# A change to a kernel

A Trainium2 kernel in raw Bass. Each change is traced through the code before it is run; then its result is given, and at the end why.

## The inputs

From the reference program:

~~~python
kernel_name = 'mk_adaln_d1_jaxref_r8_cb290e'
_drawn_inputs = setup_inputs
def setup_inputs(seed: int=0):
    np.random.seed(seed)
    _w = jnp.asarray
    def _L0_attn_setup():
        import jax, jax.numpy as jnp
        import numpy as np
        B, T, DM = (1, 1024, 128)
        DS, DC, EXP = (16, 4, 2)
        DI = DM * EXP
        key = jax.random.key(seed)
        ks = jax.random.split(key, 6)
        sc = lambda k, shape, s: jax.random.normal(k, shape, jnp.float32) * s
        return {'x': jax.random.normal(ks[0], (B, T, DM), jnp.float32), 'W_in': sc(ks[1], (DM, 2 * DI), 0.02), 'conv_w': sc(ks[2], (DI, 1, DC), 0.2), 'conv_b': jnp.zeros((DI,), jnp.float32), 'W_x': sc(ks[3], (DI, 2 * DS + 1), 0.02), 'A_log': jnp.log(jnp.arange(1, DS + 1, dtype=jnp.float32)), 'D': jnp.ones((DI,), jnp.float32), 'W_out': sc(ks[4], (DI, DM), 0.02)}
    _L0_attn_in = _L0_attn_setup()
    def _L0_ffn_setup():
        import jax, jax.numpy as jnp
        import numpy as np
        B, S, D = (4, 256, 128)
        E = 8
        TOPK = 2
        I = 938
        def _swiglu(x, gate_up, down):
            h = jnp.einsum('bsd,fd->bsf', x, gate_up)
            g, u = jnp.split(h, 2, axis=-1)
            return jnp.einsum('bsi,di->bsd', jax.nn.silu(g) * u, down)
        key = jax.random.key(seed)
        ks = jax.random.split(key, 6)
        scale = 1.0 / np.sqrt(D)
        return {'hidden_states': jax.random.normal(ks[0], (B, S, D), dtype=jnp.float32), 'gate_weight': jax.random.normal(ks[1], (E, D), dtype=jnp.float32) * scale, 'shared_gate_up': jax.random.normal(ks[2], (2 * I, D), dtype=jnp.float32) * scale, 'shared_down': jax.random.normal(ks[3], (D, I), dtype=jnp.float32) * (1.0 / np.sqrt(I)), 'experts_gate_up': jax.random.normal(ks[4], (E, 2 * I, D), dtype=jnp.float32) * scale, 'experts_down': jax.random.normal(ks[5], (E, D, I), dtype=jnp.float32) * (1.0 / np.sqrt(I))}
    _L0_ffn_in = _L0_ffn_setup()
    _L0_c = _w((lambda *s: np.random.randn(*s).astype(np.float32) * 0.05)(16, 128))
    _L0_wmod = _w((lambda *s: np.random.randn(*s).astype(np.float32) * 0.05)(128, 6 * 128) * 128 ** (-0.5))
    _d = {'L0_attn_x': _L0_attn_in['x'], 'L0_attn_W_in': _L0_attn_in['W_in'], 'L0_attn_conv_w': _L0_attn_in['conv_w'], 'L0_attn_conv_b': _L0_attn_in['conv_b'], 'L0_attn_W_x': _L0_attn_in['W_x'], 'L0_attn_A_log': _L0_attn_in['A_log'], 'L0_attn_D': _L0_attn_in['D'], 'L0_attn_W_out': _L0_attn_in['W_out'], 'L0_ffn_gate_weight': _L0_ffn_in['gate_weight'], 'L0_ffn_shared_gate_up': _L0_ffn_in['shared_gate_up'], 'L0_ffn_shared_down': _L0_ffn_in['shared_down'], 'L0_ffn_experts_gate_up': _L0_ffn_in['experts_gate_up'], 'L0_ffn_experts_down': _L0_ffn_in['experts_down'], 'L0_c': _L0_c, 'L0_wmod': _L0_wmod}
    _x0 = _d['L0_attn_x']
    _d['L0_attn_x'] = jax.random.normal(jax.random.fold_in(jax.random.key(seed), 1), (16, 256, 128), dtype=_x0.dtype)
    del _x0
    return _d
def setup_inputs(seed=0):
    import zlib
    import numpy as np
    out = dict(_drawn_inputs(seed))
    spreads = {'L0_attn_conv_b': (0.0, 0.1), 'L0_attn_D': (1.0, 0.2)}
    factors = {}
    for name, (base, spread) in spreads.items():
        noise = np.random.default_rng([zlib.crc32(name.encode()), seed]).standard_normal(out[name].shape)
        drawn = base * np.exp(spread * noise) if base else spread * noise
        out[name] = jnp.asarray(drawn.astype(out[name].dtype))
    for name, factor in factors.items():
        out[name] = (out[name] * factor).astype(out[name].dtype)
    return out
~~~

## The kernel

This version passes the check below. Parts that the changes do not touch are left out, as marked.

~~~python
from contextlib import ExitStack
import numpy as np
import concourse.bass as bass
from concourse import mybir
F32 = mybir.dt.float32
F32R = mybir.dt.float32r
I32 = mybir.dt.int32
U32 = mybir.dt.uint32
ALU = mybir.AluOpType
ACT = mybir.ActivationFunctionType
AX = mybir.AxisListType
P = 128
SEQS = 16
SEQ = 256
TOKENS = SEQS * SEQ
CH = TOKENS // P
G = 8
GC = CH // G
GS = SEQS // G
GT = GC * P
DI = 2 * P
NS = 16
XD = 2 * NS + 1
TAPS = 4
# ... lines 25 to 27 left out
E = 8
FF = 938
FC = 8
FL = FF - (FC - 1) * P
WC = 3 * FC * P
TILE = 512
TR = TILE // P
REGION = TOKENS + TILE
ROW = P + 2
# ... lines 37 to 39 left out
CONST = ("ident", "below7", "above7", "lvl6", "lvl5", "lvl4", "later16", "upto16", "before", "ones")
def constants():
# ... lines 42 to 47 left out
    mats = [u == t, u > t, u <= t, span(64), span(32), span(16), same & (u > t), same & (u >= t), u < t, u >= 0]
# ... lines 49 to 53 left out
    for want in (1, 0):
        cols = [np.full((P, 1), par == want) for par in (0, 1)]
        for half in LEVELS[1:]:
            for b in range(P // (2 * half)):
                cols.append((u // (2 * half) == b) & ((u // half) % 2 == want))
        roles.append(np.concatenate(cols, 1))
    expert = np.arange(E)[None, :] + 0 * u
    seg = np.tile(np.arange(GC) > 0, E)[None, :] & (u >= 0)
    many = np.arange(E)[None, :] * TILE + 0 * u
    small = np.concatenate([upto, equal, block, *roles, seg, E - expert, expert * REGION, many], 1)
    big = np.concatenate([np.broadcast_to(m, (P, P)) for m in mats], 1)
    token = (np.arange(CH)[None, :, None] * P + np.arange(P)[:, None, None]) * 2 + np.arange(2)[None, None, :]
    return (np.ascontiguousarray(big, np.float32), np.ascontiguousarray(small, np.float32),
            np.ascontiguousarray(token, np.float32))
SMALL = {}
_at = 0
for _name, _n in (("upto", BLK), ("equal", BLK), ("block", NB), ("upper", 9), ("lower", 9), ("seg", E * GC),
                  ("rev", E), ("region", E), ("many", E)):
# ... lines 72 to 78 stand in the diff
        def sb(name, shape, dt=F32):
            return ctx.enter_context(nc.sbuf_tensor(name, shape, dt))
        def sem(name):
            return ctx.enter_context(nc.semaphore(name))
        mods_dram = nc.dram_tensor("mods_dram", (SEQS, 4, P), F32, kind="Internal").ap()
        sorted_dram = nc.dram_tensor("sorted_dram", (E * REGION, ROW), F32, kind="Internal").ap()
        result_dram = nc.dram_tensor("result_dram", (2 * TOKENS, P), F32, kind="Internal").ap()
        mats = sb("mats", [P, len(CONST), P])
        M = {n: mats[:, i, :] for i, n in enumerate(CONST)}
        small = sb("small", [P, NSMALL])
        S = {n: small[:, o:o + k] for n, (o, k) in SMALL.items()}
        token2 = sb("token2", [P, CH, 2])
        w_in = sb("w_in", [P, 4, P])
        w_out = sb("w_out", [P, 2, P])
        w_x = sb("w_x", [P, 2, XD])
        cols = sb("cols", [P, 2, TAPS + 2])
        a_log = sb("a_log", [P, NS])
        a_neg = sb("a_neg", [P, NS])
# ... lines 97 to 100 left out
        sc_t = sb("sc_t", [P, SEQS])
        shift_a = sb("shift_a", [P, SEQS])
        scale_a = sb("scale_a", [P, SEQS])
# ... lines 104 to 109 left out
        X = sb("X", [P, CH, P])
# ... lines 111 to 159 left out
        plan = sb("plan", [P, 3, E], I32)
        cmp = sb("cmp", [P, E, E])
        pad = sb("pad", [P, TR, ROW])
        xh = sb("xh", [P, TILE], F32R)
        xl = sb("xl", [P, TILE], F32R)
        stage = sb("stage", [P, WC])
        w_hi = [sb(f"w_hi{i}", [P, WC], F32R) for i in range(2)]
        w_lo = [sb(f"w_lo{i}", [P, WC], F32R) for i in range(2)]
        sg = sb("sg", [P, 3, TILE])
        prod = sb("prod", [P, 3, TILE])
        ah = sb("ah", [P, 3, TILE], F32R)
        al = sb("al", [P, 3, TILE], F32R)
        y_sb = sb("y_sb", [P, TILE])
        gated = sb("gated", [P, TILE])
# ... lines 174 to 178 left out
        fin = [stage[:, k * GC * 2 * P:(k + 1) * GC * 2 * P] for k in range(3)]
        fin += [v[:].rearrange("p h t -> p (h t)") for v in (acc, xsT, sz, xs_tok, yT)]
        fin = [v.rearrange("p (j k d) -> p j k d", j=GC, k=2) for v in fin]
        PS = ctx.enter_context(nc.psum_tensor("PS", [P, 8, 512], F32))
        NARROW = {"gate": (5,), "up": (6,), "down": 7, "turn": 5}
        WIDE = {"gate": (0, 1, 2), "up": (3, 4, 5), "down": 6, "turn": 7}
        X_BANK = (0, 1, 1, 0)
        COUNTS = PS[:, 1, 0:2 * E]
        LAST_COUNTS = PS[:, 7, 0:2 * E]
        def bank(kind, where, c=0):
            b = where[kind]
# ... lines 190 to 196 stand in the diff
            cg_done levels_in pairs_in levels_exp pairs_exp pq_ready pqT_done pqT_ready cg_used pairs_ready
            m_done mT_ready mo_ready y_done y_ready o_done var_b eps_b rstd_b shift_b nx_b h2_ready h2_both h2T_done
            xh_ready xl_ready logits_done lg_ready soft_in soft_out picked_ready counts_done counts_read
            rows_ready sorted_out dve_chain raw_in split_hi split_done  piece_hi piece_done gate_done up_done silu_done prod_done
            ah_ready al_ready al_late down_done y_bank_done y_sb_ready yt_done y_out gated_free tile_in xt_done rh_ready
            rl_ready aux_read aux_moved results_out plan_ready pads_out final_added final_gated final_sum final_ready_dve final_ready_pool
            out_done gb_in""".split()
        names += [f"final_in{g}" for g in range(G)]
        s = {n: sem("s_" + n) for n in names}
        block = ctx.enter_context(nc.Block())
# ... lines 207 to 212 stand in the diff
        def tile_count(engine, e):
            return engine.value_load(plan[0:1, 0, bass.ds(e, 1)], min_val=1, max_val=MAX_TILES)
        def tiles_of(engine, e):
            tiles = tile_count(engine, e)
            first = engine.value_load(plan[0:1, 1, bass.ds(e, 1)], min_val=0, max_val=MAX_FIRST)
            return tiles, first
        @block.sync
        def _(sp):
            def load_raw(x):
                gu = a["w_gu"][bass.ds(x, 1)].rearrange("o d f -> (o d) f")
                dn = a["w_dn"][bass.ds(x, 1)].rearrange("o f d -> (o f) d")
                last = FC - 1
                sp.dma_start(stage[:, 0:FF], gu[:, 0:FF]).then_inc(s["raw_in"], 16)
                sp.dma_start(stage[:, FC * P:FC * P + FF], gu[:, FF:2 * FF]).then_inc(s["raw_in"], 16)
                sp.dma_start(stage[:, 2 * FC * P:2 * FC * P + last * P].rearrange("p (c d) -> p c d", d=P),
                             dn[0:last * P, :].rearrange("(c p) d -> p c d", p=P)).then_inc(s["raw_in"], 16)
                sp.dma_start(stage[0:FL, 2 * FC * P + last * P:WC], dn[last * P:FF, :]).then_inc(s["raw_in"], 16)
            x_view = a["x"].rearrange("(c p) d -> p c d", p=P)
            def load_x(c0, n):
# ... lines 232 to 249 stand in the diff
            sp.dma_start(mods_dram, mod_rows[:]).then_inc(s["mods_out"], 16)
            sp.wait_ge(s["stage_clear"], 1)
            load_raw(0)
            sp.wait_ge(s["mods_out"], 16)
            def load_tab(g):
                sp.dma_start(tab[:], mods_dram[bass.ds(g * GS, GS), 0:3, :].unsqueeze(0).to_broadcast(
                    [P, GS, 3, P])).then_inc(s["tab_in"], 16)
            def load_tab_g(g):
                sp.dma_start(tab_g[:], mods_dram[bass.ds(g * GS, GS), 3, :].unsqueeze(0).to_broadcast(
# ... lines 259 to 261 left out
            sp.dma_start(gb_all[:], mods_dram[:, 3, :].unsqueeze(0).to_broadcast([P, SEQS, P])).then_inc(s["gb_in"], 16)
            sp.wait_ge(s["split_done"], 1)
            load_raw(1)
            with sp.Fori(1, G) as g:
                sp.wait_ge(s["tab_free"], g)
# ... lines 267 to 296 stand in the diff
            out_view = a["out"].rearrange("(c p) d -> p c d", p=P)
            for g in range(G):
                sp.dma_start(fin[g], res[:, g * GC:(g + 1) * GC]).then_inc(s[f"final_in{g}"], 16)
            for q in range(G // 2):
                sp.wait_ge(s["final_ready_dve"], q + 1)
                apart(sp)
                sp.wait_ge(s["final_ready_pool"], q + 1)
                sp.dma_start(out_view[:, q * 2 * GC:(q + 1) * 2 * GC, :], X[:, q * 2 * GC:(q + 1) * 2 * GC, :]).then_inc(
                    s["out_done"], 16)
            sp.wait_ge(s["tile_in"], 16 * (count + 1))
            apart(sp)
            sp.wait_ge(s["out_done"], 16 * G // 2)
        @block.gpsimd
        def _(pool):
            V = nc.gpsimd
            def split_hi(x, buf):
                pool.wait_ge(s["raw_in"], 16 * NRAW * (x + 1))
                apart(pool)
                V.tensor_tensor(w_hi[buf][:], stage[:], M["ones"][:, 0:1].to_broadcast([P, WC]), ALU.mult).then_inc(
                    s["split_hi"], 1)
            def split_lo(x, buf):
                pool.wait_ge(s["split_hi"], x + 1)
                V.tensor_tensor(w_lo[buf][:], stage[:], w_hi[buf][:].bitcast(F32), ALU.subtract).then_inc(
                    s["split_done"], 1)
            def split_piece(g):
                n = WC // (G - 2)
                at = bass.ds((g - 1) * n, n)
                pool.wait_ge(s["raw_in"], 16 * NRAW * 2)
# ... lines 325 to 328 left out
                V.tensor_tensor(w_lo[1][:, at], stage[:, at], w_hi[1][:, at].bitcast(F32), ALU.subtract).then_inc(
                    s["piece_done"], 1)
            def low(I, c):
                pool.wait_ge(s["ah_ready"], I * FC + c + 1)
                V.tensor_tensor(al[:, c % 3, :], prod[:, c % 3, :], ah[:, c % 3, :].bitcast(F32),
                                ALU.subtract).then_inc(s["al_late"], 1)
            def head_root(step, c0, n):
                at = slice(c0, c0 + n)
                pool.wait_ge(s["var_a"], step)
                apart(pool)
                V.tensor_scalar_add(rstd_a[:, at], mv_a[:, at, 1], EPS).then_inc(s["eps_a"], 1)
                pool.wait_ge(s["eps_a"], step)
                V.tensor_tensor(rstd_a[:, at], rstd_a[:, at], minus_half[:, at], ALU.pow).then_inc(s["rstd_a"], 1)
                pool.wait_ge(s["rstd_a"], step)
                V.tensor_tensor(shift_n[:, at], rstd_a[:, at], away_a[:, at], ALU.mult).then_inc(s["shift_a"], 1)
# ... lines 344 to 351 left out
            def expand_c(g):
                full = [P, GC, BLK, NS]
                pool.wait_ge(s["dbc_ready"], g + 1)
                V.tensor_tensor(c_exp[:], dbc[:, :, 1 + NS:XD].unsqueeze(2).to_broadcast(full),
                                S["equal"].unsqueeze(1).unsqueeze(3).to_broadcast(full), ALU.mult).then_inc(
                    s["cexp_ready"], 1)
            def pairs_by_b(g):
                for k in range(2):
                    j0, j1 = k * GC // 2, (k + 1) * GC // 2
                    pool.wait_ge(s["cg_used"], 2 * g + k + 1)
                    V.tensor_tensor(pair[:, j0:j1], pair[:, j0:j1],
                                    dB[:, j0:j1].unsqueeze(2).to_broadcast([P, GC // 2, BLK, NS]),
                                    ALU.mult).then_inc(s["pairs_ready"], 1)
            def sort_rows(g, k):
                if k == 0:
                    pool.wait_ge(s["rows_ready"], g + 1)
                    apart(pool)
                for j in range(GC):
                    pool.indirect_dma_start(
                        out=sorted_dram, out_offset=bass.IndirectOffsetOnAxis(
                            ap=slot[:, k, j:j + 1].bitcast(U32), axis=0),
                        in_=h2[:, k, j, :], in_offset=None, bounds_check=E * REGION - 1,
                        oob_is_err=False).then_inc(s["sorted_out"], 16)
            def add_shared(g):
                pool.wait_ge(s["y_out"], g + 1)
# ... lines 377 to 382 stand in the diff
            pool.wait_ge(s["setup_mem"], 1)
# ... lines 384 to 400 stand in the diff
                    sort_rows(g - 1, 0)
                    sort_rows(g - 1, 1)
                    low(g - 1, 4)
                inverse_root(g)
                if prev:
                    low(g - 1, 5)
                if head:
                    expand_c(g + 1)
                if prev:
                    low(g - 1, 6)
                    low(g - 1, 7)
                    add_shared(g - 1)
# ... lines 413 to 423 stand in the diff
            pool.wait_ge(s["plan_ready"], 1)
            def results(i):
                pool.wait_ge(s["y_out"], SHARED + 1 + i)
                apart(pool)
                for r in range(TR):
                    pool.indirect_dma_start(
                        out=result_dram, out_offset=bass.IndirectOffsetOnAxis(
                            ap=aux_d[:, r:r + 1].bitcast(U32), axis=0),
                        in_=y_rows[:, r, :], in_offset=None, bounds_check=2 * TOKENS - 1,
                        oob_is_err=False).then_inc(s["results_out"], 16)
            def expert(e, buf, more):
                tiles, first = tiles_of(pool, e)
                if more:
                    pool.wait_ge(s["y_bank_done"], SHARED + first)
                    split_hi(e + 2, 1 - buf)
                    split_lo(e + 2, 1 - buf)
                with pool.Fori(0, tiles) as t:
                    results(first + t + 1)
            results(0)
            with pool.Fori(0, E // 2 - 1) as k:
# ... lines 444 to 460 left out
        def _(pe):
            def mm(out, lhsT, rhs, start=True, stop=True, **k):
                return nc.tensor.matmul(out, lhsT, rhs, start=start, stop=stop, **k)
# ... lines 464 to 520 left out
            def project_in(g, m, tailed):
# ... lines 522 to 527 left out
                mm(PS[:, X_BANK[m], :], w_in[:, m, :], hT[:]).then_inc(s["xz_done"], 1)
# ... lines 529 to 535 left out
            def turn_xs(g, first):
                if not first:
                    pe.wait_ge(s["y_ready"], 2 * g)
                for j in range(GC):
                    for h in range(2):
                        c0 = (j % 2) * DI + h * P
# ... lines 542 to 550 left out
            def sum_spans(g):
# ... lines 552 to 557 left out
                mm(PS[:, 2, 320:320 + GC * BLK], M["later16"], dl_upto[:].rearrange("p j a -> p (j a)")).then_inc(
# ... lines 559 to 592 left out
            def turn_h2(g, more):
                pe.wait_ge(s["h2_ready"], g + 1)
                if more:
# ... lines 596 to 599 left out
            def route(g):
                pe.wait_ge(s["xh_ready"], g + 1)
                pe.wait_ge(s["xl_ready"], g + 1)
                for j in range(GC):
                    o = PS[:, 1, j * E:(j + 1) * E]
                    mm(o, xl[:, j * P:(j + 1) * P], gate_hi[:], True, False)
                    mm(o, xh[:, j * P:(j + 1) * P], gate_lo[:], False, False)
                    last = mm(o, xh[:, j * P:(j + 1) * P], gate_hi[:], False, True)
                last.then_inc(s["logits_done"], 1)
            def count_picks(g, counts):
                pe.wait_ge(s["picked_ready"], g + 1)
                mm(counts[:, 0:E], M["before"], ranks[:, :, GC - 1])
                mm(counts[:, E:2 * E], M["ones"], ranks[:, :, GC - 1]).then_inc(s["counts_done"], 1)
            pe.wait_ge(s["c_in"], 32)
# ... lines 614 to 625 stand in the diff
            gather_c(0)
            def body(g, prev, head):
                if prev:
# ... lines 629 to 642 left out
                if prev:
                    count_picks(g - 1, COUNTS)
# ... lines 645 to 690 left out
            body(0, False, True)
            pe.wait_ge(s["split_done"], 1)
            apart(pe)
            with pe.Fori(1, G - 1) as g:
                body(g, True, True)
# ... lines 696 to 708 stand in the diff
            turn_result(G - 1, WIDE)
            def turn_tile(i):
# ... lines 711 to 717 left out
            def tile_body(buf, i):
                I = SHARED + i
                pe.wait_ge(s["rh_ready"], i + 1)
                for c in range(FC):
                    gate_up(buf, I, c, WIDE, (s["rl_ready"], i + 1) if c == 0 else None)
                    if c == 1:
                        turn_result(I - 1, WIDE)
                    if c >= 2:
                        down(buf, I, c - 2, WIDE)
# ... lines 727 to 730 left out
            def expert(e, buf, first=None):
                if first is None:
                    tiles, first = tiles_of(pe, e)
                else:
                    tiles = tile_count(pe, e)
                pe.wait_ge(s["split_done"], e + 2)
                apart(pe)
                with pe.Fori(0, tiles) as t:
                    tile_body(buf, first + t)
                return first + tiles
            with pe.Fori(0, E // 2 - 1) as k:
                expert(2 * k + 1, 0, expert(2 * k, 1))
            count = expert(E - 1, 0, expert(E - 2, 1))
            pe.wait_ge(s["rl_ready"], count + 1)
            turn_result(SHARED + count - 1, WIDE)
        @block.scalar
        def _(act):
            A = nc.scalar
            def silu(I, c, where):
                act.wait_ge(s["gate_done"], I * FC + c + 1)
                if where is NARROW and c >= 3:
                    act.wait_ge(s["prod_done"], I * FC + c - 2)
                A.activation(sg[:, c % 3, :], bank("gate", where, c), ACT.Silu).then_inc(s["silu_done"], 1)
            def high(I, c, where):
                act.wait_ge(s["prod_done"], I * FC + c + 1)
                if where is NARROW and c >= 3:
                    act.wait_ge(s["down_done"], I * (FC - 3) + c - 2)
                A.copy(ah[:, c % 3, :], product_in(where, c)).then_inc(s["ah_ready"], 1)
            def keep_result(I, where):
                act.wait_ge(s["y_bank_done"], I + 1)
                A.copy(y_sb[:], bank("down", where)).then_inc(s["y_sb_ready"], 1)
# ... lines 762 to 768 left out
            def last_tap(g, h):
                act.wait_ge(s["xz_done"], 4 * g + h + 1)
                src = PS[:, X_BANK[h], :]
                A.copy(xcp[:, h, :, TAPS - 1:], src.rearrange("p (q t) -> p q t", q=GS))
                A.activation(acc[:, h, :], src, ACT.Identity, bias=cols[:, h, TAPS:TAPS + 1],
                             scale=cols[:, h, TAPS - 1:TAPS]).then_inc(s["tap_ready"], 1)
            def silu_z(g, h, first=False):
# ... lines 776 to 778 left out
                A.activation(sz[:, h, :], PS[:, X_BANK[2 + h], :], ACT.Silu).then_inc(s["sz_ready"], 1)
            def silu_x(g, h, first=False):
# ... lines 781 to 783 left out
                A.activation(xsT[:, h, :], acc[:, h, :], ACT.Silu).then_inc(s["xs_ready"], 1)
            def softplus(g):
                act.wait_ge(s["nabs_ready"], g + 1)
                A.activation(sp1[:], sp0[:], ACT.Exp).then_inc(s["exp1_done"], 1)
                act.wait_ge(s["exp1_done"], g + 1)
                A.activation(sp2[:], sp1[:], ACT.Ln, bias=1.0).then_inc(s["soft_ready"], 1)
            def keep_xs(g):
                for k in range(2):
                    act.wait_ge(s["xst_done"], 2 * g + k + 1)
                    A.copy(xs_tok[:, 2 * k:2 * k + 2, :].rearrange("p j d -> p (j d)"), PS[:, 3 + k, :]).then_inc(
                        s["xst_ready"], 1)
            def level_decays(g):
                act.wait_ge(s["levels_in"], g + 1)
                A.activation(lev[:], lev[:], ACT.Exp).then_inc(s["levels_exp"], 1)
            def pair_decays(g):
                for k in range(2):
                    act.wait_ge(s["pairs_in"], 2 * g + k + 1)
                    v = pair[:, 2 * k:2 * k + 2].rearrange("p j a n -> p (j a n)")
                    A.activation(v, v, ACT.Exp).then_inc(s["pairs_exp"], 1)
            def keep_factors(g):
                for k in range(2):
                    act.wait_ge(s["pqT_done"], 2 * g + k + 1)
                    A.copy(pqT[:, k].rearrange("p j t -> p (j t)"), PS[:, 3 + k, :]).then_inc(s["pqT_ready"], 1)
            def keep_next(g):
                act.wait_ge(s["m_done"], g + 1)
                A.copy(mT[:, :, 1, :], PS[:, 2, 0:GS * P].rearrange("p (q t) -> p q t", q=GS)).then_inc(
                    s["mo_ready"], 1)
            def keep_h2(g, first):
# ... lines 812 to 814 left out
                A.copy(xh[:], PS[:, 0, :]).then_inc(s["xh_ready"], 1)
            def copy_h2(g):
                act.wait_ge(s["h2_ready"], g + 1)
                A.copy(h2[:, 1, :, 0:P], h2[:, 0, :, 0:P]).then_inc(s["h2_both"], 1)
            def head_norm(g, seen):
                act.wait_ge(s["shift_a"], seen)
                for j in range(GC):
                    c = bass.ds(g * GC + j, 1)
                    last = A.activation(nx_a[:, j, :], X[:, c, :].rearrange("p o d -> p (o d)"), ACT.Identity,
                                        bias=shift_n[:, c], scale=rstd_a[:, c])
                last.then_inc(s["nx_ready"], 1)
            def tail_norm(g):
                act.wait_ge(s["shift_b"], g + 1)
                for j in range(GC):
                    c = bass.ds(g * GC + j, 1)
                    last = A.activation(nx_b[:, j, :], X[:, c, :].rearrange("p o d -> p (o d)"), ACT.Identity,
                                        bias=shift_b[:, j:j + 1], scale=rstd_b[:, j:j + 1])
                last.then_inc(s["nx_b"], 1)
            def exp_and_ln():
                A.preload_act_table_set("natural_log_exp_and_others")
# ... lines 835 to 846 stand in the diff
            silu_z(0, 1, True)
# ... lines 848 to 861 stand in the diff
                if prev:
                    silu(g - 1, 0, NARROW)
# ... lines 864 to 866 left out
                if prev:
                    silu(g - 1, 1, NARROW)
                    copy_h2(g - 1)
                    silu(g - 1, 2, NARROW)
# ... lines 871 to 876 stand in the diff
                    last_tap(g + 1, 0)
                if prev:
                    silu(g - 1, 4, NARROW)
                    high(g - 1, 1, NARROW)
                if head:
                    last_tap(g + 1, 1)
                if prev:
                    high(g - 1, 2, NARROW)
                    silu(g - 1, 5, NARROW)
                    silu(g - 1, 6, NARROW)
# ... lines 887 to 889 left out
                if prev:
                    high(g - 1, 3, NARROW)
                    high(g - 1, 4, NARROW)
# ... lines 893 to 895 left out
                if prev:
                    silu(g - 1, 7, NARROW)
                    high(g - 1, 5, NARROW)
# ... lines 899 to 902 left out
                if prev:
                    high(g - 1, 6, NARROW)
                if head:
                    keep_xs(g + 1)
                if prev:
                    high(g - 1, 7, NARROW)
# ... lines 909 to 914 left out
            body(0, False, True)
            with act.Fori(1, G - 1) as g:
# ... lines 917 to 926 stand in the diff
                act.wait_ge(s["xt_done"], i + 1)
                A.copy(xh[:], PS[:, 7, :]).then_inc(s["rh_ready"], 1)
                act.wait_ge(s["aux_moved"], i + 1)
                A.copy(aux_next[:], xin[:, :, P:P + 2]).then_inc(s["aux_read"], 1)
            def move_aux(i):
                act.wait_ge(s["results_out"], 64 * (i + 1))
                act.wait_ge(s["aux_read"], i + 2)
                A.copy(aux_w[:], aux_next[:, :, 0])
                A.copy(aux_d[:], aux_next[:, :, 1]).then_inc(s["aux_moved"], 1)
            split_tile(0)
            with act.Fori(0, E) as e:
                tiles, first = tiles_of(act, e)
                with act.Fori(0, tiles) as t:
                    i = first + t
                    silu(SHARED + i, 0, WIDE)
                    for c in range(FC):
                        if c + 1 < FC:
                            silu(SHARED + i, c + 1, WIDE)
                        high(SHARED + i, c, WIDE)
# ... lines 946 to 950 left out
        def _(dve):
# ... lines 952 to 964 left out
            def moments(src, n, stats, mv, away, done):
# ... lines 966 to 973 left out
                V.tensor_scalar_mul(away, mv[:, :, 0], -1.0).then_inc(done, 1)
            def product(I, c, where):
                dve.wait_ge(s["silu_done"], I * FC + c + 1)
                dve.wait_ge(s["up_done"], I * FC + c + 1)
                if where is NARROW and 3 <= c < CUT + 3:
                    dve.wait_ge(s["al_ready"], I * CUT + c - 2)
                elif where is NARROW and c >= CUT + 3:
                    dve.wait_ge(s["al_late"], I * (FC - CUT) + c - CUT - 2)
                V.tensor_tensor(product_in(where, c), bank("up", where, c), sg[:, c % 3, :], ALU.mult).then_inc(
                    s["prod_done"], 1)
            def low(I, c, where):
                dve.wait_ge(s["ah_ready"], I * FC + c + 1)
                V.tensor_tensor(al[:, c % 3, :], product_in(where, c), ah[:, c % 3, :].bitcast(F32),
                                ALU.subtract).then_inc(s["al_ready"], 1)
            def head_moments(c0, n):
                at = slice(c0, c0 + n)
                moments(lambda j: X[:, c0 + j, :], n, stats_a[:, at, :], mv_a[:, at, :], away_a[:, at], s["var_a"])
# ... lines 991 to 1070 left out
            def residual(g):
# ... lines 1072 to 1074 left out
                xg = X[:, bass.ds(g * GC, GC), :]
# ... lines 1076 to 1080 left out
            def second_norm(g, first):
# ... lines 1082 to 1084 left out
                if not first:
                    dve.wait_ge(s["sorted_out"], 16 * 2 * GC * g)
                V.tensor_tensor(by_seq(h2[:, 0, :, 0:P]), by_seq(nx_b[:]), bc(tab[:, :, 1:2, :], seq),
                                ALU.add).then_inc(s["h2_ready"], 1)
# ... lines 1089 to 1094 stand in the diff
            def take_logits(g):
                dve.wait_ge(s["logits_done"], g + 1)
                V.tensor_copy(lg[:].rearrange("p j e -> p (j e)"), PS[:, 1, 0:GC * E]).then_inc(s["lg_ready"], 1)
                dve.wait_ge(s["lg_ready"], g + 1)
            ge = [P, GC, E]
            def pick(g):
                rev = bc(S["rev"].unsqueeze(1), ge)
                for k in range(2):
                    src = lg if k == 0 else r2
                    link(V.tensor_reduce(top[:, k, :], src[:], AX.X, ALU.max))
                    if k == 0:
                        V.tensor_tensor(ex[:], lg[:], bc(top[:, 0, :].unsqueeze(2), ge), ALU.subtract).then_inc(
                            s["soft_in"], 1)
                    link(V.tensor_tensor(r1[:], src[:], bc(top[:, k, :].unsqueeze(2), ge), ALU.is_equal))
                    link(V.tensor_tensor(r1[:], r1[:], rev, ALU.mult))
                    link(V.tensor_reduce(top[:, 2, :], r1[:], AX.X, ALU.max))
# ... lines 1111 to 1117 left out
            def weights(g):
                dve.wait_ge(s["soft_out"], g + 1)
                link(V.tensor_reduce(top[:, 3, :], ex[:], AX.X, ALU.add))
                V.reciprocal(top[:, 4, :], top[:, 3, :])
                link(V.tensor_tensor(r1[:], ex[:], oh[:, 1], ALU.mult))
                link(V.tensor_reduce(top[:, 5, :], r1[:], AX.X, ALU.add))
                link(V.tensor_tensor(top[:, 5, :], top[:, 5, :], top[:, 4, :], ALU.mult))
                link(V.scalar_tensor_tensor(top[:, 6, :], top[:, 4, :], 1e-8, top[:, 5, :], ALU.add, ALU.add))
                link(V.reciprocal(top[:, 7, :], top[:, 6, :]))
            def place(g, counts):
# ... lines 1128 to 1134 left out
                for k in range(2):
                    V.tensor_tensor(h2[:, k, :, P], top[:, 4 + k, :], top[:, 7, :], ALU.mult)
                    V.tensor_copy(h2[:, k, :, P + 1],
                                  token2[:, bass.ds(g * GC, GC), k:k + 1].rearrange("p j o -> p (j o)"))
                    last = V.tensor_tensor(oh[:, k], oh[:, k], ranks[:].rearrange("p e j -> p j e"), ALU.mult)
                link(last)
                link(V.tensor_reduce(top[:, 8:10, :], oh[:], AX.X, ALU.add))
                V.tensor_copy(slot[:], top[:, 8:10, :]).then_inc(s["rows_ready"], 1)
            def gate_shared(g, where):
# ... lines 1144 to 1147 left out
                V.tensor_tensor(gated[:].rearrange("p (q k d) -> p q k d", q=GS, k=2),
                                bank("turn", where).rearrange("p (q k d) -> p q k d", q=GS, k=2),
                                bc(tab_g[:].unsqueeze(2), seq), ALU.mult).then_inc(s["y_out"], 1)
                dve.wait_ge(s["y_out"], g + 1)
                apart(dve)
                V.engine_nop().then_inc(s["tab_g_free"], 1)
            dve.wait_ge(s["x_in"], 16)
# ... lines 1155 to 1162 stand in the diff
            link(V.tensor_copy(mod_rows[:, 3, :], rows[:, 3, :]))
            for k, m in enumerate((0, 3)):
                V.tensor_scalar(mod_tmp[:, k, :], mod_rows[:, m, :], 0.0, 2.0, ALU.is_ge, ALU.mult)
# ... lines 1166 to 1171 left out
            last.then_inc(s["mods_rows"], 1)
            dve.wait_ge(s["consts_in"], 16 * NCONST)
            V.tensor_copy(base[:], S["region"])
            link(V.tensor_copy(gate_hi[:], gate_w[:]))
            link(V.tensor_tensor(gate_lo[:], gate_w[:], gate_hi[:].bitcast(F32), ALU.subtract))
# ... lines 1177 to 1196 stand in the diff
                    pick(g - 1)
                sum_pairs(g)
                if prev:
                    product(g - 1, 1, NARROW)
                spread_pairs(g)
                add_pairs(g)
                if prev:
                    weights(g - 1)
                    place(g - 1, COUNTS)
                    product(g - 1, 2, NARROW)
                    low(g - 1, 0, NARROW)
# ... lines 1208 to 1224 stand in the diff
                    take_dbc(g + 1)
                if prev:
                    low(g - 1, 3, NARROW)
                if head:
                    negate_step(g + 1)
                if prev:
                    product(g - 1, 6, NARROW)
# ... lines 1232 to 1234 left out
                if prev:
                    product(g - 1, 7, NARROW)
# ... lines 1237 to 1247 left out
            body(0, False, True)
            before = chain["n"]
            with dve.Fori(1, G - 1) as g:
                chain["base"], chain["n"] = (g - 1) * PER_BODY + before, 0
                body(g, True, True)
                assert chain["n"] == PER_BODY, chain["n"]
            chain["base"], chain["n"] = (G - 2) * PER_BODY + before, 0
            body(G - 1, True, False)
# ... lines 1256 to 1263 stand in the diff
            link(V.tensor_tensor(cmp[:], bc(plan_f[:, 3, :].unsqueeze(2), [P, E, E]),
                                 bc(S["many"].unsqueeze(1), [P, E, E]), ALU.is_gt))
            link(V.tensor_reduce(plan_f[:, 0, :], cmp[:], AX.X, ALU.add))
            link(V.tensor_scalar(plan_f[:, 0, :], plan_f[:, 0, :], 1.0, None, ALU.max))
            link(V.tensor_tensor_scan(plan_f[:, 1, :], M["ones"][:, 0:E], plan_f[:, 0, :], 0.0, ALU.mult, ALU.add))
            link(V.tensor_tensor(plan_f[:, 1, :], plan_f[:, 1, :], plan_f[:, 0, :], ALU.subtract))
# ... lines 1270 to 1277 stand in the diff
                dve.wait_ge(s["rh_ready"], i + 1)
                V.tensor_tensor(xl[:], PS[:, 7, :], xh[:].bitcast(F32), ALU.subtract).then_inc(s["rl_ready"], 1)
# ... lines 1280 to 1286 left out
            with dve.Fori(0, E) as e:
                tiles, first = tiles_of(dve, e)
                with dve.Fori(0, tiles) as t:
                    i = first + t
                    product(SHARED + i, 0, WIDE)
                    for c in range(FC):
                        if c == 2:
                            give_rows(i)
                        if c + 1 < FC:
                            product(SHARED + i, c + 1, WIDE)
# ... lines 1297 to 1302 left out
            for step in range(G + 2):
                if step < G:
                    dve.wait_ge(s[f"final_in{step}"], 16)
# ... lines 1306 to 1322 left out
def kernel(L0_attn_x, L0_attn_W_in, L0_attn_conv_w, L0_attn_conv_b, L0_attn_W_x, L0_attn_A_log, L0_attn_D,
# ... lines 1324 to 1328 left out
    big, small, token = constants()
# ... lines 1330 to 1352 left out
~~~

## The check

Each version is built for the chip and then run in the instruction-level simulator with its race detector on. The run must end, and the outputs must be finite and agree with the reference within bounds. A version can fail by a data race, a semaphore race, a deadlock, NaN or inf, wrong values, a read of memory that it has not written, or a refusal by the build. The simulator fills memory that was never written with NaN and refuses most reads of bytes that still belong to an earlier tile.

## Change 1, to the kernel above

~~~diff
--- before.py
+++ after.py
@@ -72,7 +72,7 @@
     SMALL[_name] = (_at, _n)
     _at += _n
 NSMALL = _at
-NCONST = 9
+NCONST = 6
 def adaln_block(nc, a):
     ctx = ExitStack()
     with ctx:
@@ -190,7 +190,7 @@
             return PS[:, b if isinstance(b, int) else b[c % len(b)], :]
         def product_in(where, c):
             return prod[:, c % 3, :] if where is NARROW else bank("up", where, c)
-        names = """passed consts_in x_in c_in setup_mem stage_clear silu_c mods_pe mods_rows mods_out a_neg_ready
+        names = """passed first_in consts_in x_in c_in setup_mem stage_clear silu_c mods_pe mods_cols mods_rows mods_out a_neg_ready
             tab_in tab_free tab_g_in tab_g_free
             var_a eps_a rstd_a shift_a nx_ready nxT_done hT_ready xz_done tap_ready conv_done sz_ready xs_ready
             dbc_done dbc_ready xst_done xst_ready nabs_ready exp1_done soft_ready delta_ready cexp_ready spans_done
@@ -207,6 +207,8 @@
         def apart(engine):
             engine.sem_inc(s["passed"], 1)
         CUT = FC // 2
+        NFIRST = 3
+        EARLY = 14
         NRAW = 4
         MAX_TILES = TOKENS // TILE
         MAX_FIRST = 2 * TOKENS // TILE + E
@@ -232,18 +234,19 @@
                 sp.dma_start(X[:, c0:c0 + n, :], x_view[:, c0:c0 + n, :]).then_inc(s["x_in"], 16)
             def const(dst, src):
                 sp.dma_start(dst, src).then_inc(s["consts_in"], 16)
+            def first(dst, src):
+                sp.dma_start(dst, src).then_inc(s["first_in"], 16)
             load_x(0, GC)
-            sp.wait_ge(s["x_in"], 16)
             sp.dma_start(c_t[:], a["c_t"]).then_inc(s["c_in"], 16)
             sp.dma_start(stage[:, 0:6 * P], a["L0_wmod"]).then_inc(s["c_in"], 16)
-            const(mats[:].rearrange("p m t -> p (m t)"), a["big"])
-            const(w_in[:].rearrange("p m t -> p (m t)"), a["L0_attn_W_in"])
-            const(cols[:], a["cols"].rearrange("(h p) d -> p h d", p=P))
+            first(mats[:].rearrange("p m t -> p (m t)"), a["big"])
+            first(w_in[:].rearrange("p m t -> p (m t)"), a["L0_attn_W_in"])
+            first(cols[:], a["cols"].rearrange("(h p) d -> p h d", p=P))
+            const(w_x[:], a["L0_attn_W_x"].rearrange("(h p) d -> p h d", p=P))
+            const(a_log[:], a["a_log"].to_broadcast([P, NS]))
             const(small[:], a["small"])
             const(token2[:], a["token"])
             const(w_out[:], a["L0_attn_W_out"].rearrange("(h p) d -> p h d", p=P))
-            const(w_x[:], a["L0_attn_W_x"].rearrange("(h p) d -> p h d", p=P))
-            const(a_log[:], a["a_log"].to_broadcast([P, NS]))
             const(gate_w[:], a["gate_t"])
             load_x(GC, CH - GC)
             sp.wait_ge(s["mods_rows"], 1)
@@ -267,30 +270,36 @@
                 load_tab(g)
                 sp.wait_ge(s["tab_g_free"], g)
                 load_tab_g(g)
+            def pad_rows(e):
+                row = sp.value_load(plan[0:1, 2, bass.ds(e, 1)], min_val=0, max_val=(E - 1) * REGION + TOKENS)
+                sp.dma_start(sorted_dram[bass.ds(row, TILE)].rearrange("(p r) d -> p (r d)", p=P),
+                             pad[:].rearrange("p r d -> p (r d)")).then_inc(s["pads_out"], 16)
+            sp.wait_ge(s["split_done"], 2)
+            load_raw(2)
             sp.wait_ge(s["plan_ready"], 1)
             sp.wait_ge(s["setup_mem"], 2)
-            for e in range(E):
-                row = sp.value_load(plan[0:1, 2, e:e + 1], min_val=e * REGION, max_val=e * REGION + TOKENS)
-                sp.dma_start(sorted_dram[bass.ds(row, TILE)].rearrange("(p r) d -> p (r d)", p=P),
-                             pad[:].rearrange("p r d -> p (r d)")).then_inc(s["pads_out"], 16)
-            sp.wait_ge(s["pads_out"], 16 * E)
+            pad_rows(0)
             sp.wait_ge(s["sorted_out"], 16 * 2 * CH)
             def load_tile(row, i):
                 sp.wait_ge(s["aux_read"], i + 1)
                 sp.dma_start(xin[:].rearrange("p r d -> p (r d)"),
                              sorted_dram[bass.ds(row, TILE)].rearrange("(p r) d -> p (r d)", p=P)).then_inc(
                     s["tile_in"], 16)
-            def expert(e, more):
+            def expert(e, raw, more):
                 tiles, first = tiles_of(sp, e)
-                if more:
+                if raw:
                     sp.wait_ge(s["split_done"], e + 2)
                     load_raw(e + 2)
+                if more:
+                    pad_rows(e + 1)
+                sp.wait_ge(s["pads_out"], 16 * (e + 1))
                 with sp.Fori(0, tiles) as t:
                     load_tile(e * REGION + t * TILE, first + t)
                 return first + tiles
-            with sp.Fori(0, E - 1) as e:
-                expert(e, True)
-            count = expert(E - 1, False)
+            expert(0, False, True)
+            with sp.Fori(1, E - 1) as e:
+                expert(e, True, True)
+            count = expert(E - 1, False, False)
             load_tile(0, count)
             sp.wait_ge(s["results_out"], 64 * (count + 1))
             res = result_dram.rearrange("(c p k) d -> p c k d", p=P, k=2)
@@ -377,6 +386,9 @@
                 x = X[:, bass.ds(g * GC, GC), :].rearrange("p j d -> p (j d)")
                 V.tensor_tensor(x, x, gated[:], ALU.add).then_inc(s["gated_free"], 1)
             V.memset(minus_half[:], -0.5)
+            V.memset(stage[:, FF:FC * P], 0.0)
+            V.memset(stage[:, FC * P + FF:2 * FC * P], 0.0)
+            V.memset(stage[:, (3 * FC - 1) * P:WC], 0.0).then_inc(s["stage_clear"], 1)
             V.memset(gated[:], 0.0).then_inc(s["gated_free"], 1)
             V.memset(pad[:], 0.0).then_inc(s["setup_mem"], 1)
             V.memset(xcp[:, :, :, 0:TAPS - 1], 0.0)
@@ -384,17 +396,13 @@
             V.memset(pad[:, :, P + 1:P + 2], float(NOWHERE)).then_inc(s["setup_mem"], 1)
             pool.wait_ge(s["setup_mem"], 2)
             head_root(1, 0, GC)
-            pool.wait_ge(s["mods_pe"], 1)
-            V.memset(stage[:], 0.0).then_inc(s["stage_clear"], 1)
             pool.wait_ge(s["consts_in"], 16 * NCONST)
-            head_root(2, GC, GC)
             expand_c(0)
-            split_hi(0, 0)
-            head_root(3, 2 * GC, CH - 2 * GC)
+            head_root(2, GC, EARLY)
             def body(g, prev, head):
                 pairs_by_b(g)
                 if not prev:
-                    split_lo(0, 0)
+                    head_root(3, GC + EARLY, CH - GC - EARLY)
                 if prev and head:
                     split_piece(g)
                 if prev:
@@ -413,11 +421,11 @@
             body(0, False, True)
             with pool.Fori(1, G - 1) as g:
                 body(g, True, True)
-            body(G - 1, True, False)
             pool.wait_ge(s["piece_done"], G - 2)
             apart(pool)
             pool.sem_inc(s["split_hi"], 1)
             pool.sem_inc(s["split_done"], 1)
+            body(G - 1, True, False)
             sort_rows(G - 1, 0)
             sort_rows(G - 1, 1)
             add_shared(G - 1)
@@ -614,12 +622,12 @@
             pe.wait_ge(s["silu_c"], 1)
             mm(PS[:, 2, 0:SEQS], stage[:, 0:P], sc_t[:])
             mm(PS[:, 2, SEQS:2 * SEQS], stage[:, P:2 * P], sc_t[:])
-            mm(PS[0:SEQS, 1, :], sc_t[:], stage[:, 2 * P:6 * P]).then_inc(s["mods_pe"], 1)
-            pe.wait_ge(s["consts_in"], 16 * NCONST)
+            mm(PS[0:SEQS, 6, :], sc_t[:], stage[:, 2 * P:6 * P]).then_inc(s["mods_pe"], 1)
+            pe.wait_ge(s["first_in"], 16 * NFIRST)
             turn_x(0, True, False)
-            pe.wait_ge(s["mods_rows"], 1)
             for m in range(4):
                 project_in(0, m, False)
+            pe.wait_ge(s["consts_in"], 16 * NCONST)
             project_x(0)
             turn_xs(0, True)
             sum_spans(0)
@@ -696,13 +704,13 @@
             body(G - 1, True, False)
             route(G - 1)
             for c in range(FC + 2):
-                if c == 1:
-                    pe.wait_ge(s["lg_ready"], G)
-                    count_picks(G - 1, LAST_COUNTS)
                 if c == 2:
                     pe.wait_ge(s["y_out"], G - 1)
                 if c < FC:
                     gate_up(0, G - 1, c, WIDE)
+                if c == 2:
+                    pe.wait_ge(s["lg_ready"], G)
+                    count_picks(G - 1, LAST_COUNTS)
                 if c >= 2:
                     down(0, G - 1, c - 2, WIDE)
             pe.wait_ge(s["counts_read"], G)
@@ -835,12 +843,15 @@
             def router_exp(g):
                 act.wait_ge(s["soft_in"], g + 1)
                 A.activation(ex[:], ex[:], ACT.Exp).then_inc(s["soft_out"], 1)
+            def split_high():
+                act.wait_ge(s["raw_in"], 16 * NRAW)
+                A.copy(w_hi[0][:], stage[:]).then_inc(s["split_hi"], 1)
             act.wait_ge(s["c_in"], 32)
             A.activation(sc_t[:], c_t[:], ACT.Silu).then_inc(s["silu_c"], 1)
-            act.wait_ge(s["consts_in"], 16 * NCONST)
             head_norm(0, 1)
-            act.wait_ge(s["mods_rows"], 1)
+            act.wait_ge(s["mods_cols"], 1)
             modulate(0)
+            act.wait_ge(s["first_in"], 16 * NFIRST)
             last_tap(0, 0)
             last_tap(0, 1)
             silu_z(0, 0, True)
@@ -848,14 +859,12 @@
             silu_x(0, 0, True)
             silu_x(0, 1, True)
             exp_and_ln()
+            act.wait_ge(s["consts_in"], 16 * NCONST)
             A.activation(a_neg[:], a_log[:], ACT.Exp).then_inc(s["a_neg_ready"], 1)
             softplus(0)
             keep_xs(0)
             level_decays(0)
             pair_decays(0)
-            def step(I, c, where):
-                silu(I, c, where)
-                high(I, c, where)
             def body(g, prev, head):
                 if head:
                     head_norm(g + 1, 3 if prev else 2)
@@ -871,6 +880,8 @@
                     router_exp(g - 1)
                     high(g - 1, 0, NARROW)
                 keep_next(g)
+                if not prev:
+                    split_high()
                 if prev:
                     silu(g - 1, 3, NARROW)
                 if head:
@@ -917,10 +928,13 @@
                 body(g, True, True)
             body(G - 1, True, False)
             copy_h2(G - 1)
+            silu(G - 1, 0, WIDE)
             for c in range(FC):
-                if c == 1:
+                if c + 1 < FC:
+                    silu(G - 1, c + 1, WIDE)
+                if c == 0:
                     router_exp(G - 1)
-                step(G - 1, c, WIDE)
+                high(G - 1, c, WIDE)
             keep_result(G - 1, WIDE)
             act.wait_ge(s["plan_ready"], 1)
             def split_tile(i):
@@ -1089,6 +1103,14 @@
                 dve.wait_ge(s["h2_ready"], g + 1)
                 apart(dve)
                 V.engine_nop().then_inc(s["tab_free"], 1)
+            def split_low(k):
+                n = WC // 3
+                at = slice(k * n, (k + 1) * n)
+                if k == 0:
+                    dve.wait_ge(s["split_hi"], 1)
+                last = V.tensor_tensor(w_lo[0][:, at], stage[:, at], w_hi[0][:, at].bitcast(F32), ALU.subtract)
+                if k == 2:
+                    last.then_inc(s["split_done"], 1)
             def low_x(g):
                 dve.wait_ge(s["xh_ready"], g + 1)
                 V.tensor_tensor(xl[:], PS[:, 0, :], xh[:].bitcast(F32), ALU.subtract).then_inc(s["xl_ready"], 1)
@@ -1155,8 +1177,8 @@
             head_moments(0, GC)
             dve.wait_ge(s["mods_pe"], 1)
             V.tensor_copy(shift_a[:], PS[:, 2, 0:SEQS])
-            V.tensor_scalar_add(scale_a[:], PS[:, 2, SEQS:2 * SEQS], 1.0)
-            rows = PS[0:SEQS, 1, :].rearrange("p (m d) -> p m d", m=4)
+            V.tensor_scalar_add(scale_a[:], PS[:, 2, SEQS:2 * SEQS], 1.0).then_inc(s["mods_cols"], 1)
+            rows = PS[0:SEQS, 6, :].rearrange("p (m d) -> p m d", m=4)
             V.tensor_copy(mod_rows[:, 1, :], rows[:, 1, :])
             V.tensor_scalar_add(mod_rows[:, 2, :], rows[:, 2, :], 1.0)
             V.tensor_copy(mod_rows[:, 0, :], rows[:, 0, :])
@@ -1177,20 +1199,21 @@
             V.memset(aux_w[:], 0.0)
             V.memset(aux_d[:], NOWHERE).then_inc(s["aux_moved"], 1)
             dve.wait_ge(s["setup_mem"], 2)
+            dve.wait_ge(s["first_in"], 16 * NFIRST)
             conv(0, 0)
             conv(0, 1)
+            dve.wait_ge(s["x_in"], 32)
+            head_moments(GC, EARLY)
             dve.wait_ge(s["a_neg_ready"], 1)
             link(V.tensor_scalar_mul(a_neg[:], a_neg[:], -1.0))
-            dve.wait_ge(s["x_in"], 32)
-            head_moments(GC, GC)
             take_dbc(0)
             negate_step(0)
             make_delta(0)
+            head_moments(GC + EARLY, CH - GC - EARLY)
             level_exponents(0)
             pair_exponents(0)
             factors(0)
             pairs_by_c(0)
-            head_moments(2 * GC, CH - 2 * GC)
             def body(g, prev, head):
                 if prev:
                     product(g - 1, 0, NARROW)
@@ -1208,17 +1231,23 @@
                 if head:
                     conv(g + 1, 0)
                 gate_y(g, 0)
+                if not prev:
+                    split_low(0)
                 if prev:
                     product(g - 1, 3, NARROW)
                     low(g - 1, 1, NARROW)
                     low(g - 1, 2, NARROW)
                 gate_y(g, 1)
+                if not prev:
+                    split_low(1)
                 if prev:
                     product(g - 1, 4, NARROW)
                 if head:
                     conv(g + 1, 1)
                 residual(g)
                 tail_moments(g)
+                if not prev:
+                    split_low(2)
                 if prev:
                     product(g - 1, 5, NARROW)
                 if head:
@@ -1256,8 +1285,8 @@
             g = G - 1
             pick(g)
             product(g, 0, WIDE)
+            weights(g)
             low(g, 0, WIDE)
-            weights(g)
             place(g, LAST_COUNTS)
             dve.wait_ge(s["counts_read"], G)
             link(V.tensor_tensor(plan_f[:, 3, :], base[:], S["region"], ALU.subtract))
@@ -1270,8 +1299,10 @@
             V.tensor_copy(plan[:, 2, :], base[:])
             V.tensor_copy(plan[:, 0:2, :], plan_f[:, 0:2, :]).then_inc(s["plan_ready"], 1)
             V.engine_nop().then_inc(s["aux_read"], 1)
+            product(g, 1, WIDE)
             for c in range(1, FC):
-                product(g, c, WIDE)
+                if c + 1 < FC:
+                    product(g, c + 1, WIDE)
                 low(g, c, WIDE)
             gate_shared(g, WIDE)
             def take_tile(i):
~~~

### Trace

1. Hunks in order.
 - `NCONST` goes from 9 to 6; semaphores `first_in` and `mods_cols` are added; `NFIRST = 3`, `EARLY = 14`.
 - SP prologue: `sp.wait_ge(s["x_in"], 16)` is deleted; `mats`, `w_in`, `cols` move to `first_in`; `w_x`, `a_log` load earlier.
 - SP tail: pad stores become `pad_rows(e)`, one expert ahead; `load_raw(2)` moves before `plan_ready`.
 - Pool: three gap memsets replace the full `stage` clear; `split_hi(0)`/`split_lo(0)` leave; `head_root` spans change; the `split_hi`/`split_done` bumps precede `body(G - 1)`.
 - PE: modulation rows go to bank 6; waits are retargeted; the last `count_picks` and its `lg_ready` wait move from `c == 1`, before `gate_up`, to `c == 2`, after it.
 - ACT: `split_high` writes `w_hi[0]`; waits change; the last shared tile runs one `silu` ahead.
 - DVE: `split_low` writes `w_lo[0]` in thirds; `mods_cols` is incremented; moments, `weights` and products are reordered.

2. Constant counts. `first` is called for `mats`, `w_in`, `cols`: 3, equal to `NFIRST`. `const` is called for `w_x`, `a_log`, `small`, `token2`, `w_out`, `gate_w`: 6, equal to `NCONST`. Waits at 48 and 96 ask for the whole total, so no subset of completions can meet them. These close.

3. `stage` clear. FF = 938, FC*P = 1024, WC = 3072. The gaps are 938:1024, 1962:2048 and 2944:3072. The modulation weights occupy 0:768, so the early memsets miss them. `load_raw(0)` writes 0:938, 1024:1962, 2048:2944 and, on 42 partitions, 2944:3072. Only the last range overlaps a memset, and SP waits `stage_clear`, which that memset carries. SP also waits `mods_rows`, which DVE raises after `mods_pe`, so the PE reads of `stage` are over. All 3072 columns have a writer before `split_high` reads them after `raw_in` 64. This closes.

4. Does `x_in` still mean what its waits say? The writers are `load_x(0, GC)` and `load_x(GC, CH - GC)`, both ending in `.then_inc(s["x_in"], 16)`. The first reader is `dve.wait_ge(s["x_in"], 16)` before `head_moments(0, GC)`, which reads `X[:, 0:4, :]`. Before the change SP stopped at `sp.wait_ge(s["x_in"], 16)` after the first load, so the second could not be in flight until the first had its full 16.
 After it, SP issues load 1, `c_t`, the weights, three `first`, six `const` and load 2 with no wait anywhere. The next SP wait is `mods_rows`, which comes after load 2. Up to 32 increments are therefore outstanding while DVE waits for 16.

5. Could queue order save step 4? Both loads are issued by SP and have 128 partitions. The Trainium skill's page on DMA bandwidth and descriptors says completion is not FIFO per issuing engine, and that two in-flight DMAs sharing one semaphore let a wait pass on increments of the later one before the earlier has landed. For example, 15 increments of load 1 plus one of load 2 make 16, while one engine's share of `X[:, 0:4, :]` is missing. DMAs between the loads lengthen the gap but order nothing. The printed `final_in{g}` semaphores, one for each load in a batch issued without waits, show the form that avoids this. The suspicion is followed to a finding: the wait at 16 can be met by different increments. DVE's later wait at 32 is a full total and is sound.

6. `pads_out`, same question. SP runs `pad_rows(0)`, waits `sorted_out`, then in `expert(0, False, True)` runs `pad_rows(1)` and waits `pads_out >= 16`. Two stores are outstanding against a threshold of 16. For e = 3, pad 4 is issued before a wait at 64, with 80 possible. For e = 7 there is no further pad and 128 is a total. So the wait of e = 0 has the same fault, and `load_tile` may read rows of region 0 before their pads land. The old loop waited for all 8 stores at once. This is a second finding of the same kind, much later in the run.

7. Raw weight indices. `load_raw(2)` waits `split_done` 2. The loop e = 1..6 loads 3..8 at `split_done` 3..8. Pool's `expert(e)` splits e + 2. Indices 0..8 are covered once each. `split_done` reaches 1 from `split_low(2)` and 2 from Pool after `piece_done` G - 2, and pieces need the second raw load, which waits for the first value. This closes.

8. Setup banks. Bank 6 rows are read by DVE before its `conv` calls; bank 2 columns are read before `mods_cols`, which ACT awaits before `modulate`. ACT's `cols` reads follow `first_in`, as do DVE's `conv` reads. `project_x` follows `consts_in`, so `w_x` is present. Details of `project_x` and `turn_x` are left out.

9. Last shared tile on PE. `route(G - 1)` writes logits to `PS[:, 1, ...]`, and DVE's `take_logits` copies them and raises `lg_ready`. `WIDE["gate"]` is `(0, 1, 2)`, so `gate_up(0, G - 1, 1, WIDE)` writes bank 1. Formerly PE waited `lg_ready` G at c = 1 before that call. Now the wait stands after `gate_up` of c = 2. No printed line orders the c = 1 matmul behind DVE's read of the logits; `y_out` G - 1 is awaited only at c = 2 and belongs to the earlier tile. The body of `gate_up` is left out, so a hidden wait cannot be excluded, but on the printed lines this is a possible bank 1 data race, and the PSUM page says two engines on one bank are not arbitrated.

10. Deadlock in that tail. ACT does silu 0, silu 1, `router_exp`, high 0; DVE does pick, product 0, weights, low 0, place, and product 1 after `plan_ready`. PE's counts need `y_out` G - 1, `picked_ready` and `lg_ready`, and its `down(0)` comes after them. `weights` needs `soft_out`, which ACT reaches after silu 1, needing `gate_done` for c = 1, which PE supplies without DVE on the printed lines. No cycle is seen.

11. Ranking. The `x_in` wait is the first cross-engine wait on loaded data, and its two unordered increment sources exist on every schedule, since SP issues both without a wait. The `lg_ready` move and the `pads_out` waits come long after. The forecast is a semaphore race on `x_in`, with the bank 1 race as the next candidate should same-queue loads be counted as ordered.

Verdict before the run: it fails with a semaphore race (chance of passing: 6 in 100).

### Result

The version failed with a semaphore race.

~~~text
SemaphoreRace: SP (I-64) increments semaphore 103:s_x_in from 16 to 32 and is not ordered after DVE (I-2887)'s wait for it >= 16, which can be met by SP (I-52) (incremented it to 16) and also by this update: on hardware the wait may pass after either.
~~~

## Trying a fix

Step 4 found it: SP I-64, the second `load_x`, takes `s_x_in` from 16 to 32 unordered after DVE I-2887's wait for 16, which I-52 should meet. SP must wait before that load. Step 6's `pads_out` wait of e = 0 shares the slip; step 9's bank 1 guard is mended too.

~~~diff
--- before.py
+++ after.py
@@ -249,4 +249,5 @@
             const(w_out[:], a["L0_attn_W_out"].rearrange("(h p) d -> p h d", p=P))
             const(gate_w[:], a["gate_t"])
+            sp.wait_ge(s["x_in"], 16)
             load_x(GC, CH - GC)
             sp.wait_ge(s["mods_rows"], 1)
@@ -291,7 +292,7 @@
                     sp.wait_ge(s["split_done"], e + 2)
                     load_raw(e + 2)
+                sp.wait_ge(s["pads_out"], 16 * (e + 1))
                 if more:
                     pad_rows(e + 1)
-                sp.wait_ge(s["pads_out"], 16 * (e + 1))
                 with sp.Fori(0, tiles) as t:
                     load_tile(e * REGION + t * TILE, first + t)
@@ -705,4 +706,6 @@
             route(G - 1)
             for c in range(FC + 2):
+                if c == 1:
+                    pe.wait_ge(s["lg_ready"], G)
                 if c == 2:
                     pe.wait_ge(s["y_out"], G - 1)
@@ -710,5 +713,4 @@
                     gate_up(0, G - 1, c, WIDE)
                 if c == 2:
-                    pe.wait_ge(s["lg_ready"], G)
                     count_picks(G - 1, LAST_COUNTS)
                 if c >= 2:
~~~

SP now issues the second `x` load after the first one's 16 increments, and pad e + 1 after pad e has landed, so each later increment follows those counted. The `lg_ready` wait stands again before the bank 1 matmul and needs only `route(G - 1)`, already issued, so no cycle is expected. A remaining race among the moved setup or tail steps, resting on left-out lines, is the main risk. Chance of passing: 77 in 100.

The patched version passed the check.

The run confirms that the patched version passes in the simulator; it was not run on a chip. The new SP wait cures the `x_in` race. It gives up the overlap of the two `X` loads, and the `pads_out` hunk gives up that of pad stores 0 and 1. The `lg_ready` hunk takes back part of the change and guesses at the left-out body of `gate_up`. Neither of these hunks was tested alone.

## Why change 1 failed

The deleted `sp.wait_ge(s["x_in"], 16)` was what separated the two `X` loads: nothing could add to `x_in` again until the first load had its full 16.

The deciding rule is this: a partial wait on DMA increments is safe only when the later increment is ordered after the wait or after the increments that the wait counted. SP issued both loads without a wait between them, so neither held, and the message names the two increments that could meet the wait. A chip could be harmed too: the Trainium skill's page on DMA bandwidth and descriptors reports stale data on trn2 from such sharing, and `head_moments(0, GC)` could read partitions of `X[:, 0:4, :]` whose data had not landed.

The trace in hindsight. The forecast was right. Steps 4 and 5 decided it: up to 32 increments outstanding against a wait for 16, with no queue order to help.

Step 6's second race on `pads_out` was never reported by a run, because the first message came before it. The patched version waits for pad e before it issues pad e + 1, so its pass does not show what the lines of the failing version would have done.

Step 9's bank 1 suspicion also stays open and rests partly on the omitted body of `gate_up`: the patched version awaits `lg_ready` before the c = 1 matmul. Step 8 left the details of `project_x` and `turn_x` open; the patched version passes with its PE setup lines as the change left them.

To carry over. When a change removes a wait between two DMAs that increment one semaphore, check every wait on it for less than the total then outstanding; such a partial wait is safe if the next DMA is issued only after that wait has passed, or only after the increments that it counts have arrived. Otherwise each DMA in flight needs its own semaphore, or the wait must ask for the whole total.
